# A change to a kernel

A Trainium2 kernel in raw Bass. Each change is traced through the code before it is run; then its result is given, and at the end why.

## The inputs

From the reference program:

~~~python
kernel_name = 'mk_decoder_preln_d4_seqx_r4_38baa7'
~~~

The reference program's inputs, by name, type and shape:

~~~text
x: float32 [16, 128, 256]
ctx_768: float32 [16, 128, 192]
L0_attn_Wq: float32 [256, 256]
L0_attn_bq: float32 [256]
L0_attn_Wk: float32 [256, 256]
L0_attn_bk: float32 [256]
L0_attn_Wv: float32 [256, 256]
L0_attn_bv: float32 [256]
L0_attn_Wo: float32 [256, 256]
L0_attn_bo: float32 [256]
L0_xattn_Wq: float32 [256, 256]
L0_xattn_bq: float32 [256]
L0_xattn_Wk: float32 [192, 256]
L0_xattn_bk: float32 [256]
L0_xattn_Wv: float32 [192, 256]
L0_xattn_bv: float32 [256]
L0_xattn_Wo: float32 [256, 256]
L0_xattn_bo: float32 [256]
L0_xattn_ln_gamma: float32 [256]
L0_xattn_ln_beta: float32 [256]
L0_ffn_Wr: float32 [256, 32]
L0_ffn_br: float32 [32]
L0_ffn_Wg_s: float32 [256, 128]
L0_ffn_bg_s: float32 [128]
L0_ffn_Wu_s: float32 [256, 128]
L0_ffn_bu_s: float32 [128]
L0_ffn_Wd_s: float32 [128, 256]
L0_ffn_bd_s: float32 [256]
L0_ffn_Wg: float32 [32, 256, 128]
L0_ffn_bg: float32 [32, 128]
L0_ffn_Wu: float32 [32, 256, 128]
L0_ffn_bu: float32 [32, 128]
L0_ffn_Wd: float32 [32, 128, 256]
L0_ffn_bd: float32 [32, 256]
L1_attn_W_q: float32 [256, 256]
L1_attn_W_k: float32 [256, 256]
L1_attn_W_v: float32 [256, 256]
L1_attn_W_o: float32 [256, 256]
L1_attn_centers: float32 [16, 64, 16]
L1_attn_log_scales: float32 [16, 64]
L1_attn_amplitudes: float32 [16, 64]
L1_xattn_Wq: float32 [256, 1024]
L1_xattn_Wk: float32 [192, 1024]
L1_xattn_Wv: float32 [192, 1024]
L1_xattn_Wo: float32 [1024, 256]
L1_xattn_bo: float32 [256]
L1_ffn_w_gate: float32 [1024, 256]
L1_ffn_w_up: float32 [1024, 256]
L1_ffn_w_down: float32 [256, 1024]
L2_attn_norm_w: float32 [256]
L2_attn_out_w_blk: float32 [256, 512]
L2_attn_out_b_blk: float32 [256]
L2_attn_f_in_w: float32 [1288, 256]
L2_attn_f_conv_w: float32 [768, 4]
L2_attn_f_conv_b: float32 [768]
L2_attn_f_dt_bias: float32 [8]
L2_attn_f_A_log: float32 [8]
L2_attn_f_D: float32 [8]
L2_attn_f_gnorm_w: float32 [512]
L2_attn_f_out_w: float32 [256, 512]
L2_attn_b_in_w: float32 [1288, 256]
L2_attn_b_conv_w: float32 [768, 4]
L2_attn_b_conv_b: float32 [768]
L2_attn_b_dt_bias: float32 [8]
L2_attn_b_A_log: float32 [8]
L2_attn_b_D: float32 [8]
L2_attn_b_gnorm_w: float32 [512]
L2_attn_b_out_w: float32 [256, 512]
L2_xattn_Wq: float32 [256, 512]
L2_xattn_Wk: float32 [192, 512]
L2_xattn_Wv: float32 [192, 512]
L2_xattn_Wout: float32 [512, 256]
L2_xattn_bout: float32 [256]
L2_ffn_Wg: float32 [256, 8]
L2_ffn_W1: float32 [8, 256, 512]
L2_ffn_W2: float32 [8, 512, 256]
L3_attn_proj_w: float32 [256, 256]
L3_attn_proj_b: float32 [256]
L3_attn_wq: float32 [16, 16, 16]
L3_attn_wk: float32 [16, 16, 16]
L3_xattn_Wq: float32 [256, 512]
L3_xattn_Wk: float32 [192, 512]
L3_xattn_Wv: float32 [192, 512]
L3_xattn_Wo: float32 [512, 256]
L3_xattn_bo: float32 [256]
L3_ffn_W_fc: float32 [1024, 256]
L3_ffn_b_fc: float32 [1024]
L3_ffn_A_fc: float32 [16, 256]
L3_ffn_B_fc: float32 [1024, 16]
L3_ffn_W_proj: float32 [256, 1024]
L3_ffn_b_proj: float32 [256]
L3_ffn_A_proj: float32 [16, 1024]
L3_ffn_B_proj: float32 [256, 16]
~~~

## The kernel

This version passes the check below. Parts that the changes do not touch are left out, as marked.

~~~python
from contextlib import ExitStack, contextmanager
from itertools import count
import numpy as np
import concourse.bass as bass
from concourse import mybir
F32 = mybir.dt.float32
BF16 = mybir.dt.bfloat16
I32 = mybir.dt.int32
ALU = mybir.AluOpType
ACT = mybir.ActivationFunctionType
AX = mybir.AxisListType
P = 128
# ... lines 13 to 17 left out
GT = GROUP * SEQ
TOKENS = BATCH * SEQ
PAD = 32
# ... lines 21 to 24 left out
def sl(i, n=P):
    return slice(i * n, (i + 1) * n)
# ... lines 27 to 31 left out
def phase(k, title, signals):
    nc = k.nc
    mine, other = k.banks[k.turn], k.banks[1 - k.turn]
    k.turn = 1 - k.turn
    k.count += 1
    with ExitStack() as stack:
        sems = {}
        for number, name in zip(mine, signals.split()):
            sems[name] = stack.enter_context(nc.semaphore(f"{title}{k.count}_{name}", num=number))
        with nc.Block() as block:
            @block.sync
            def _(sp):
                sp.sem_clear(range(other[0], other[-1] + 1))
            yield block, sems
# ... lines 46 to 74 left out
        def _(pe):
            merged(pe, "tensor")
        @block.vector
        def _(dve):
            merged(dve, "vector")
        @block.scalar
        def _(act):
            merged(act, "scalar")
        @block.gpsimd
        def _(pool):
            merged(pool, "gpsimd")
        @block.sync
        def _(sp):
            merged(sp, "sync")
class Link:
    def __init__(self, engine, sem):
        self.engine, self.sem, self.count = engine, sem, 0
    def __call__(self, instruction):
        instruction.then_inc(self.sem, 1)
        self.count += 1
        self.engine.wait_ge(self.sem, self.count)
def load_part(pairs):
    part = Part("load", "loaded")
    @part.sync
    def _(sp, s):
        for dst, src in pairs:
            sp.dma_start(dst, src).then_inc(s["loaded"], 16)
        sp.wait_ge(s["loaded"], 16 * len(pairs))
        yield
# ... lines 104 to 110 left out
    for _, _, _, engine, _ in jobs:
        place.append((engine, counts[engine]))
        counts[engine] += 1
    part = Part(title, "product_ready act_took dve_took")
    def bank(n):
        rows, columns = jobs[n][:2]
        return k.ps[0:rows, banks[n % B], 0:columns]
    @part.tensor
    def _(pe, s):
        for n, job in enumerate(jobs):
            if n >= B:
                engine, at = place[n - B]
                pe.wait_ge(s[f"{engine}_took"], at + 1)
            job[2](nc, bank(n)).then_inc(s["product_ready"], 1)
            yield
    @part.scalar
    def _(act, s):
        for n, job in enumerate(jobs):
            yield
            if job[3] == "act":
                act.wait_ge(s["product_ready"], n + 1)
                job[4](nc, "act", bank(n)).then_inc(s["act_took"], 1)
    @part.vector
    def _(dve, s):
        for n, job in enumerate(jobs):
            yield
            if job[3] == "dve":
                dve.wait_ge(s["product_ready"], n + 1)
                job[4](nc, "dve", bank(n)).then_inc(s["dve_took"], 1)
# ... lines 140 to 152 left out
        for i, block in enumerate(blocks):
# ... lines 154 to 174 left out
def feature_jobs(dst, weights, source, rows, width, bias=None, n0=0):
# ... lines 176 to 181 left out
def token_pairs(k, source, rows, j, weights, columns, bias=None):
# ... lines 183 to 196 left out
        last = nc.vector.bn_stats(k.stats[:, j, :], source(j))
    link(last)
    for j in range(GROUP):
        last = nc.vector.bn_aggr(k.moments[:, j, :], k.stats[:, j, :])
# ... lines 201 to 208 left out
    part = Part("norm", "step measured rooted normed turned")
# ... lines 210 to 212 left out
    def _(dve, s):
        row_stats(k, dve, Link(dve, s["step"]), source, s["measured"])
        yield
        dve.wait_ge(s["rooted"], 1)
        for j in range(GROUP):
            nc.vector.tensor_scalar(k.normed[:, j, :], source(j), k.moments[:, j, 0:1], k.rstd[:, j:j + 1],
                                    ALU.subtract, ALU.mult).then_inc(s["normed"], 1)
        yield
        dve.wait_ge(s["turned"], GROUP)
        nc.vector.tensor_copy(dst(1), k.ps[:, banks[1], :])
        if all_tokens is not None:
            nc.vector.tensor_copy(all_tokens[:, 1, bass.ds(g * GT, GT)], k.ps[:, banks[1], :])
        yield
    @part.tensor
    def _(pe, s):
        for j in range(GROUP):
            pe.wait_ge(s["normed"], j + 1)
            for kt in range(KD):
                last = nc.tensor.transpose(k.ps[:, banks[kt], sl(j)], k.normed[:, j, sl(kt)], k.ident[:, :])
            last.then_inc(s["turned"], 1)
            yield
    @part.scalar
    def _(act, s):
        row_rstd(k, act, s["measured"], s["rooted"])
        yield
        act.wait_ge(s["turned"], GROUP)
        nc.scalar.activation(dst(0), k.ps[:, banks[0], :], ACT.Copy)
        if all_tokens is not None:
            nc.scalar.activation(all_tokens[:, 0, bass.ds(g * GT, GT)], k.ps[:, banks[0], :], ACT.Copy)
        yield
# ... lines 243 to 297 left out
        def _(dve, s):
            nc.vector.memset(minus[:, :, :], -10000.0)
            nc.vector.memset(k.zeros[:, :], 0.0)
            for half in range(2):
                nc.vector.memset(v[half][:, :, :, :, :], 0.0)
            yield
# ... lines 304 to 337 left out
            def _(sp):
                for rows in k.routed:
                    tiles = rows.shape[0] // P
                    sp.dma_start(rows.rearrange("(i p) d -> p i d", p=P), k.zeros[:, :].unsqueeze(1).broadcast_to([P, tiles, DIM])).then_inc(k.zeroed, 16)
# ... lines 342 to 571 left out
def cross_attention(k, layer, heads, wo_name, bo_name):
    nc = k.nc
    W = heads * 64
    T = W // P
    PB = heads // 8
    SPG = GROUP * PB
    PAIRS = GROUPS * SPG
# ... lines 579 to 843 left out
def l0_xattn(k):
# ... lines 845 to 848 left out
    with ExitStack() as stack:
# ... lines 850 to 915 left out
        with phase(k, "attention", names) as (block, s_):
# ... lines 917 to 922 left out
            def _(sp):
                for dst, src in loads:
                    sp.dma_start(dst, src).then_inc(s_["loaded"], 16)
# ... lines 926 to 1017 left out
            def _(dve):
# ... lines 1019 to 1040 left out
                        v_.tensor_tensor(whole.rearrange("p a d -> p (a d)"), job_bank, bqk[:, :], ALU.add).then_inc(s_["dve_took"], 1)
# ... lines 1042 to 1061 left out
                def add_y(b):
# ... lines 1063 to 1067 left out
                    row = y[g % 2][:, j, :]
# ... lines 1069 to 1095 left out
                def normalise_y(g):
                    for j in range(GROUP):
                        row = y[g % 2][:, j, :]
# ... lines 1099 to 1221 left out
def l0_ffn(k):
# ... lines 1223 to 1236 left out
    with ExitStack() as stack:
# ... lines 1238 to 1242 left out
        rows = sb(k, stack, "rows", [P, BATCH, DIM])
# ... lines 1244 to 1246 left out
        affinity, rest = sb(k, stack, "affinity", [P, 8, E]), sb(k, stack, "rest", [P, 8, E])
# ... lines 1248 to 1250 left out
        which, which_now = sb(k, stack, "which", [P, 8, TOP], mybir.dt.uint32), sb(k, stack, "which_now", [P, 8 * TOP])
# ... lines 1252 to 1258 left out
        before = sb(k, stack, "before", [P, P])
# ... lines 1260 to 1317 left out
        with phase(k, "experts", names) as (block, s), ExitStack() as more:
# ... lines 1319 to 1370 left out
            def _(pe):
                expert_of = {}
                def make(job):
# ... lines 1374 to 1407 left out
                    last.then_inc(s["made"], 1)
# ... lines 1409 to 1412 left out
                def turn(m):
# ... lines 1414 to 1416 left out
                    if m % BATCHED == 0:
                        count = min(BATCHED, ALL - m)
                        _, values = nc.values_load_multi_w_load_instructions(
# ... lines 1420 to 1468 left out
            def _(act):
                def root(part):
                    act.wait_ge(s["measured"], part + 1)
                    tiles = (slice(0, GROUP), slice(GROUP, BATCH))[part]
                    nc.scalar.activation(rstd[:, tiles], rstd[:, tiles], ACT.Sqrt).then_inc(s["rooted"], 1)
                def take_job(job):
# ... lines 1475 to 1487 left out
                    nc.scalar.activation(out, source, function).then_inc(s["act_took"], 1)
# ... lines 1489 to 1510 left out
            def _(dve):
                v = nc.vector
                link = Link(dve, s["step"])
                def norm(part):
# ... lines 1515 to 1523 left out
                    v.reciprocal(rstd[:, both], rstd[:, both]).then_inc(s["measured"], 1)
                    dve.wait_ge(s["rooted"], part + 1)
                    for t in tiles:
                        v.tensor_scalar(rows[:, t, :], k.x[:, t, :], moments[:, t, 0:1], rstd[:, t:t + 1], ALU.subtract, ALU.mult).then_inc(s["normed"], 1)
# ... lines 1528 to 1544 left out
                def mark(g):
                    T = SIZES[g]
# ... lines 1547 to 1555 left out
                    v.tensor_scalar(mine[:, 0:E * T].rearrange("p (e t) -> p t e", e=E), rest[:, 0:T, :], 0.0, None, ALU.is_lt).then_inc(s["marked"], 1)
# ... lines 1557 to 1567 left out
                def rank(g):
                    T = SIZES[g]
# ... lines 1570 to 1584 left out
                    v.tensor_tensor(mine_slots, mine_slots, within, ALU.add).then_inc(s["dve_took"], 1)
# ... lines 1586 to 1595 left out
                def own(g):
# ... lines 1597 to 1599 left out
                    v.scalar_tensor_tensor(one_hot[:, BEGIN[g]:BEGIN[g] + count], tile_number[:, 0:count], k.ps[0:3 * E, 0, P:P + 1],
                                           behind[:, 0:count], ALU.is_ge, ALU.subtract).then_inc(s["dve_took"], 1)
                    job_made(dve, ("own", g))
                    v.tensor_scalar(owner[0:1, BEGIN[g]:BEGIN[g] + count], k.ps[0:1, 0, 256:256 + count], float(E - 1), None, ALU.min).then_inc(s["dve_took"], 1)
# ... lines 1604 to 1654 left out
def l2_ffn(k):
# ... lines 1656 to 1658 left out
    M = INNER // P
# ... lines 1660 to 1664 left out
    with ExitStack() as stack:
        wg, a = weights(k, stack, n + "Wg", KD, E)
        experts = sb(k, stack, "experts", [P, E, COLS])
        rows = sb(k, stack, "rows", [P, BATCH, DIM])
# ... lines 1669 to 1677 left out
        same, earlier, before, inner, order = (sb(k, stack, m, [P, P]) for m in ("same", "earlier", "before", "inner", "order"))
# ... lines 1679 to 1714 left out
        with phase(k, "route", names) as (block, s), ExitStack() as more:
# ... lines 1716 to 1735 left out
            def _(pool):
                pool.wait_ge(s["normed"], BATCH)
                pool.wait_ge(s["indexed"], 1)
                for t in range(BATCH):
                    nc.gpsimd.indirect_dma_start(rows_dram[:, :], bass.IndirectOffsetOnAxis(index[:, t:t + 1], 0), rows[:, t, :], None).then_inc(k.scattered[3], 16)
                for r in range(4):
                    pool.wait_ge(s[f"wrote{r}"], 16 * len(range(r, TILES, 4)))
                pool.wait_ge(k.scattered[3], 16 * BATCH)
                for t in range(BATCH):
                    nc.gpsimd.indirect_dma_start(rows[:, t, :], None, back_dram[:, :], bass.IndirectOffsetOnAxis(index[:, t:t + 1], 0)).then_inc(k.gathered[2 + t // 4], 16)
            @block.tensor
            def _(pe):
# ... lines 1748 to 1778 left out
                nc.tensor.matmul(total_bank, k.ones[:, :], mine[:, :], start=True, stop=True).then_inc(s["ranked"], 1)
# ... lines 1780 to 1825 left out
            def _(act):
                act.wait_ge(s["measured"], 1)
                nc.scalar.activation(rstd[:, :], rstd[:, :], ACT.Sqrt).then_inc(s["rooted"], 1)
# ... lines 1829 to 1834 left out
                nc.scalar.activation(probs[:, :], probs[:, :], ACT.Exp).then_inc(s["exped"], 1)
# ... lines 1836 to 1843 left out
            def _(dve):
# ... lines 1845 to 1853 left out
                v.reciprocal(rstd[:, :], rstd[:, :]).then_inc(s["measured"], 1)
                dve.wait_ge(s["rooted"], 1)
                for t in range(BATCH):
                    v.tensor_scalar(rows[:, t, :], k.x[:, t, :], moments[:, t, 0:1], rstd[:, t:t + 1], ALU.subtract, ALU.mult).then_inc(s["normed"], 1)
# ... lines 1858 to 1861 left out
                v.tensor_tensor(by_token(probs), logits, to_all(peak), ALU.subtract).then_inc(s["shifted"], 1)
                dve.wait_ge(s["exped"], 1)
# ... lines 1864 to 1878 left out
                v.tensor_tensor_scan(places[:, :], k.ones[:, :], tied[:, :], 0.0, ALU.mult, ALU.add).then_inc(s["settled"], 1)
# ... lines 1880 to 1938 left out
def l3_ffn(k):
    nc = k.nc
    INNER, RANK = 1024, 16
    M = INNER // P
    n = "L3_ffn_"
    with ExitStack() as stack:
# ... lines 1945 to 1954 left out
        row_ = sb(k, stack, "row", [1, 4])
        for which, w in enumerate((wf, wp)):
            flat = w[:, :, :]
            peak, step, inverse = size[:, which, 0:1], size[:, which, 1:2], size[:, which, 2:3]
            with phase(k, "round", "step peaked turned maxed spread") as (block, s):
# ... lines 1960 to 1974 left out
                def _(pe):
                    pe.wait_ge(s["peaked"], 1)
                    nc.tensor.transpose(k.ps[0:1, 0, 0:P], peak, k.ident[:, :]).then_inc(s["turned"], 1)
                    pe.wait_ge(s["maxed"], 1)
                    nc.tensor.matmul(k.ps[:, 1, 0:1], k.ones[0:1, 0:P], row_[:, 1:2], start=True, stop=True).then_inc(s["spread"], 1)
# ... lines 1980 to 1994 left out
def l1_attn(k):
    nc = k.nc
    H, D, C = 16, 16, 64
    PAIRS, T, R = H // 2, 2, 4
    VW, PW = D + 1, 2 * D
    n = "L1_attn_"
    with ExitStack() as stack:
# ... lines 2002 to 2005 left out
        centers, where = sb(k, stack, "centers", [P, T, P]), sb(k, stack, "where", [P, T, P])
        key_centers, key_where = sb(k, stack, "key_centers", [P, T, P]), sb(k, stack, "key_where", [P, T, P])
        scales, amplitude, shift = (sb(k, stack, m, [P, PAIRS]) for m in ("scales", "amplitude", "shift"))
        key_scales = sb(k, stack, "key_scales", [P, PAIRS, P])
        shift_parts, ones = sb(k, stack, "shift_parts", [P, PAIRS, P], BF16), sb(k, stack, "ones", [P, P], BF16)
        xT = k.xT
        qT, kT, q2, k2 = ([sb(k, stack, m, [P, T, GT]) for _ in range(2)] for m in ("qT", "kT", "q2", "k2"))
        values = [sb(k, stack, "values", [P, GROUP, H, VW]) for _ in range(2)]
        near_q, near_k = (sb(k, stack, m, [P, PAIRS, GT]) for m in ("near_q", "near_k"))
        pooled, sums = sb(k, stack, "pooled", [P, GROUP, PAIRS, PW]), sb(k, stack, "sums", [P, GROUP, PAIRS, PW])
        share, oT = sb(k, stack, "share", [P, T, GT]), sb(k, stack, "oT", [P, T, GT])
        loads = a + b + c + d + [(centers[:, :, :], k.w[n + "centers"]), (where[:, :, :], k.w[n + "where"]),
# ... lines 2018 to 2078 stand in the diff
            for i, kind in enumerate(("k", "k", "q", "q")):
                if here:
                    work.append(("round", kind, g, i % 2))
                if i == 2 and 0 <= g - 1:
                    work += [("project", g - 1, j) for j in range(GROUP)]
                if there:
                    work += [[("q", g + 1, 0)], [("q", g + 1, 1)], [("k", g + 1, 0)], [("k", g + 1, 1)]][i]
            if here:
                work += [("pool", g, j) for j in range(GROUP)]
            if there:
                work += [("v", g + 1, j) for j in range(GROUP)]
            if 0 <= g + 2 < GROUPS:
                work += [("x", g + 2, kt) for kt in range(KD)]
            if here:
                work += [(kind, g, t) for t in range(T) for kind in ("sum", "mix")]
            return work
        SLOTS = range(-2, GROUPS + 1)
        JOBS = [w for g in SLOTS for w in slot_work(g) if w[0] != "round"]
        ROUNDS = [w for g in SLOTS for w in slot_work(g) if w[0] == "round"]
        TAKEN_BY = {"x": ("act",), "q": ("act",), "k": ("act",)}
        COPIES = [w for w in JOBS if w[0] in "qk"]
        def takers(job):
# ... lines 2101 to 2107 stand in the diff
            def job_taken(engine, job):
                for by in takers(job):
                    engine.wait_ge(s[f"{by}_took"], sum(by in takers(j) for j in JOBS[:JOBS.index(job) + 1]))
            def round_done(engine, name, work):
                engine.wait_ge(s[name], R * (ROUNDS.index(work) + 1))
            @block.tensor
            def _(pe):
                def measure(work):
                    _, kind, g, t = work
                    at = ROUNDS.index(work)
                    if at:
                        round_done(pe, "exped", ROUNDS[at - 1])
                    pe.wait_ge(s["squared"], COPIES.index((kind, g, T - 1)) + 1)
                    if kind == "k":
                        for r in range(R):
# ... lines 2123 to 2137 left out
                    last.then_inc(s["rounds"], 1)
                def make(job):
# ... lines 2140 to 2155 left out
                    elif kind == "pool":
# ... lines 2157 to 2159 left out
                        for p in range(PAIRS):
                            last = nc.tensor.matmul(out[:, sl(p, 2 * VW)], near_k[:, p, sl(i)],
                                                    values[g % 2][:, i, sl(p, 2), :].rearrange("p h d -> p (h d)"), start=True, stop=True)
                    elif kind == "project":
                        if i == 0:
                            job_taken(pe, ("mix", g, T - 1))
                        for t in range(T):
                            last = nc.tensor.matmul(out[:, 0:DIM], oT[:, t, sl(i)], wo[:, t, :], start=t == 0, stop=t == T - 1)
                    else:
                        if kind == "sum" and i == 0:
                            round_done(pe, "capped", ("round", "q", g, T - 1))
                            job_taken(pe, ("pool", g, GROUP - 1))
                        table = sums if kind == "sum" else pooled
                        for j in range(GROUP):
                            for r in range(R):
# ... lines 2175 to 2183 stand in the diff
            @block.scalar
            def _(act):
                def raise_round(work):
                    _, kind, g, t = work
                    act.wait_ge(s["rounds"], ROUNDS.index(work) + 1)
                    if g:
                        job_made(act, ("pool", g - 1, GROUP - 1) if kind == "k" else ("mix", g - 1, T - 1))
                    for b in range(R):
                        p = R * t + b
                        if kind == "k":
                            done = nc.scalar.activation(near_k[:, p, :], k.ps[:, b, :], ACT.Exp)
                        else:
                            done = nc.scalar.activation(near_q[:, p, :], k.ps[:, b, :], ACT.Exp, bias=shift[:, p:p + 1], scale=scales[:, p:p + 1])
                        done.then_inc(s["exped"], 1)
                def take(job):
                    kind, g, i = job
                    job_made(act, job)
                    if kind == "x":
# ... lines 2202 to 2207 stand in the diff
                            raise_round(work)
                        elif "act" in takers(work):
                            if work[0] == "x" and work[2] == 0:
                                act.wait_ge(s["measured"], work[1] + 1)
                                nc.scalar.activation(k.rstd[:, :], k.rstd[:, :], ACT.Sqrt).then_inc(s["rooted"], 1)
                            take(work)
            @block.vector
# ... lines 2215 to 2220 stand in the diff
                    for half in range(2):
                        dve.wait_ge(s["exped"], R * at + 2 * half + 2)
                        tile = (near_k if kind == "k" else near_q)[:, R * t + 2 * half:R * t + 2 * half + 2, :]
                        v.tensor_scalar(tile, tile, 1.0, None, ALU.min).then_inc(s["capped"], 2)
                def row(g, j):
                    return k.x[:, GROUP * g + j, :]
                def measure(g):
                    for j in range(GROUP):
                        last = v.bn_stats(k.stats[:, j, :], row(g, j))
                    link(last)
                    for j in range(GROUP):
                        last = v.bn_aggr(k.moments[:, j, :], k.stats[:, j, :])
                    link(last)
                    if g:
                        dve.wait_ge(s["rooted"], g)
                    link(v.tensor_scalar(k.rstd[:, :], k.moments[:, :, 1], LN_EPS, None, ALU.add))
                    v.reciprocal(k.rstd[:, :], k.rstd[:, :]).then_inc(s["measured"], 1)
                def norm(g):
                    dve.wait_ge(s["rooted"], g + 1)
                    if g:
                        job_made(dve, ("x", g - 1, KD - 1))
                    for j in range(GROUP):
                        last = v.tensor_scalar(k.normed[:, j, :], row(g, j), k.moments[:, j, 0:1], k.rstd[:, j:j + 1], ALU.subtract, ALU.mult)
                    last.then_inc(s["normed"], 1)
                def take(job):
# ... lines 2246 to 2250 left out
                    elif kind == "project":
                        last = v.tensor_tensor(row(g, i), source[:, 0:DIM], row(g, i), ALU.add)
                    elif kind == "pool":
                        for side in range(2):
                            rows = sl(side, C)
                            found = source[rows, 0:2 * VW * PAIRS].rearrange("p (a d) -> p a d", d=2 * VW)
                            by = amplitude[rows, :].unsqueeze(2).broadcast_to([C, PAIRS, D])
                            v.tensor_tensor(pooled[rows, i, :, sl(side, D)], found[:, :, VW * side:VW * side + D], by, ALU.mult)
                            last = v.tensor_tensor(sums[rows, i, :, sl(side, D)],
                                                   found[:, :, VW * side + D:VW * side + VW].broadcast_to([C, PAIRS, D]), by, ALU.mult)
                    elif kind == "sum":
                        last = v.tensor_scalar(share[:, i, :], source, 1e-6, None, ALU.add)
                    else:
                        link(v.reciprocal(share[:, i, :], share[:, i, :]))
                        last = v.tensor_tensor(oT[:, i, :], source, share[:, i, :], ALU.mult)
# ... lines 2266 to 2284 stand in the diff
                    rows, found = (qT, q2) if kind == "q" else (kT, k2)
                    nc.gpsimd.tensor_tensor(found[g % 2][:, i, :], rows[g % 2][:, i, :], rows[g % 2][:, i, :], ALU.mult).then_inc(s["squared"], 1)
def l1_ffn(k):
    nc = k.nc
    INNER = 1024
    M = INNER // P
    n = "L1_ffn_"
    with ExitStack() as stack:
        wg, a = weights(k, stack, n + "w_gate", KD, INNER)
        wu, b = weights(k, stack, n + "w_up", KD, INNER)
# ... lines 2295 to 2298 left out
        rows = sb(k, stack, "rows", [P, GROUP, INNER])
# ... lines 2300 to 2306 left out
        with phase(k, "ternary", "step summed spread") as (block, s):
            @block.vector
            def _(dve):
# ... lines 2310 to 2314 left out
                last.then_inc(s["summed"], 1)
# ... lines 2316 to 2323 left out
            def _(pe):
                pe.wait_ge(s["summed"], 1)
                nc.tensor.matmul(k.ps[:, 0, 0:3], k.ones[:, :], size[:, :, 0], start=True, stop=True).then_inc(s["spread"], 1)
# ... lines 2327 to 2344 left out
        def norm(g):
# ... lines 2346 to 2349 left out
            def _(dve, s):
                link = Link(dve, s["step"])
                row_stats(k, dve, link, source, s["measured"])
                yield
                dve.wait_ge(s["rooted"], 1)
                for j in range(GROUP):
                    last = nc.vector.tensor_scalar(k.normed[:, j, :], source(j), k.moments[:, j, 0:1], k.rstd[:, j:j + 1],
                                                   ALU.subtract, ALU.mult)
                link(last)
                round_rows(dve, link, k.normed, DIM, factor)
                yield
            @part.scalar
            def _(act, s):
                row_rstd(k, act, s["measured"], s["rooted"])
                yield
            return part
        def group(g, more):
            gemm_phase(k, "turn", turn_jobs(DIM))
            with phase(k, "up", "gated upped silued multiplied") as (block, s):
                units = [(j, c) for j in range(GROUP) for c in range(INNER // 512)]
                @block.tensor
                def _(pe):
                    for m, (j, c) in enumerate(units):
                        if m >= 4:
                            pe.wait_ge(s["silued"], m - 3)
                            pe.wait_ge(s["multiplied"], m - 3)
                        for i, sem in enumerate((s["gated"], s["upped"])):
                            for kt in range(KD):
                                last = nc.tensor.matmul(k.ps[:, 4 * i + m % 4, :], roundedT[:, kt, sl(j)],
                                                        ternary[i][:, kt * INNER + c * 512:kt * INNER + (c + 1) * 512],
                                                        start=kt == 0, stop=kt == KD - 1)
                            last.then_inc(sem, 1)
                @block.scalar
                def _(act):
                    for m, (j, c) in enumerate(units):
                        act.wait_ge(s["gated"], m + 1)
                        nc.scalar.activation(gate[:, j, sl(c, 512)], k.ps[:, m % 4, :], ACT.Silu,
                                             scale=factor[:, 0, j:j + 1]).then_inc(s["silued"], 1)
                @block.vector
                def _(dve):
                    for m, (j, c) in enumerate(units):
                        dve.wait_ge(s["upped"], m + 1)
                        dve.wait_ge(s["silued"], m + 1)
                        nc.vector.scalar_tensor_tensor(rows[:, j, sl(c, 512)], k.ps[:, 4 + m % 4, :], factor[:, 1, j:j + 1],
                                                       gate[:, j, sl(c, 512)], ALU.mult, ALU.mult).then_inc(s["multiplied"], 1)
            with phase(k, "round", "step") as (block, s):
                @block.vector
                def _(dve):
                    round_rows(dve, Link(dve, s["step"]), rows, INNER, down_factor)
# ... lines 2399 to 2409 left out
def l2_attn(k):
    nc = k.nc
    INNER, STATE, HEADS, WIDTH, TAPS = 512, 128, 8, 64, 4
    M, CH = INNER // P, (INNER + 2 * STATE) // P
# ... lines 2414 to 2418 left out
    with ExitStack() as stack:
# ... lines 2420 to 2434 left out
        with ExitStack() as inner:
# ... lines 2436 to 2447 left out
            with phase(k, "rates", "exped") as (block, s):
                @block.scalar
                def _(act):
                    nc.scalar.activation(rate[:, :], rate[:, :], ACT.Exp).then_inc(s["exped"], 1)
                @block.vector
                def _(dve):
                    nc.vector.tensor_copy(select[:, :, :], select32[:, :, :])
                    nc.vector.tensor_copy(ident[:, :], k.ident[:, :])
                    for number, d in enumerate(ways):
                        nc.vector.tensor_copy(dt_w[:, :, sl(number, HEADS)], in_w[d][0][:, :, COLS - HEADS:COLS])
                        for j in range(GROUP):
                            nc.vector.tensor_scalar(masked[d][:, j, :], small[d, "mask"][:, :], 1.0, 1e30, ALU.subtract, ALU.mult)
                    dve.wait_ge(s["exped"], 1)
                    nc.vector.tensor_scalar(rate[:, :], rate[:, :], -1.0, None, ALU.mult)
        xT = [k.xT, sb(k, stack, "xT", [P, KD, GT])]
        normed = sb(k, stack, "normed", [P, GROUP, DIM])
# ... lines 2464 to 2474 left out
        squares = sb(k, stack, "squares", [P, M, GT])
        scale = [sb(k, stack, "scale", [P, GROUP]) for _ in range(2)]
# ... lines 2477 to 2486 left out
        with phase(k, "scan", names) as (block, s):
# ... lines 2488 to 2492 left out
            def _(pe):
# ... lines 2494 to 2509 left out
                def sum_decays(g):
# ... lines 2511 to 2514 left out
                    last.then_inc(s["summed"], 1)
# ... lines 2516 to 2632 left out
            def _(act):
                def raise_rates(g):
# ... lines 2635 to 2637 left out
                    nc.scalar.activation(e[:, :, :, :], e[:, :, :, :], ACT.Exp, scale=-1.0).then_inc(s["exped_e"], 1)
# ... lines 2639 to 2641 left out
                def start(u, m):
                    act.wait_ge(s["entered"], JOBS * u + m + 1)
                    need(act, "skipped", M * (u - 1))
                    nc.scalar.activation(conved[u % 2][:, m, :], k.ps[:, 2 + (JOBS * u + m) % 3, :], ACT.Copy,
                                         scale=small[way(u), "conv_w"][:, m, TAPS - 1:TAPS]).then_inc(s["started"], 1)
# ... lines 2647 to 2650 left out
                def raise_head(u, h):
# ... lines 2652 to 2655 left out
                    last.then_inc(s["exped"], 1)
# ... lines 2657 to 2664 left out
                for u in range(-2, UNITS + 1):
# ... lines 2666 to 2676 left out
                    if is_unit(u - 1):
                        act.wait_ge(s["meant"], u)
                        nc.scalar.activation(scale[(u - 1) % 2][:, :], scale[(u - 1) % 2][:, :], ACT.Sqrt).then_inc(s["scaled"], 1)
                    g = norm_in(u)
                    if g is not None:
                        act.wait_ge(s["measured"], g + 1)
                        nc.scalar.activation(roots[:, :, :], roots[:, :, :], ACT.Sqrt).then_inc(s["rooted"], 1)
# ... lines 2684 to 2691 left out
                    if g is not None:
                        for kt in range(KD):
                            act.wait_ge(s["turned_x"], KD * g + kt + 1)
                            nc.scalar.activation(xT[g % 2][:, kt, :], k.ps[:, kt, :], ACT.Copy, scale=norm_w[:, kt:kt + 1]).then_inc(s["took_x"], 1)
            @block.gpsimd
            def _(pool):
                g_ = nc.gpsimd
                for u in range(-2, UNITS + 1):
                    if is_unit(u):
                        for h in range(HEADS):
                            if h == 0:
                                pool.wait_ge(s["took_pairs"], u + 1)
                            pool.wait_ge(s["exped"], HEADS * u + h + 1)
# ... lines 2705 to 2715 left out
                    if is_unit(u):
                        for m in range(M):
# ... lines 2718 to 2723 left out
                            g_.tensor_tensor(squares[:, m, :], y[u % 2][:, m, :], y[u % 2][:, m, :], ALU.mult).then_inc(s["squared"], 1)
            @block.vector
            def _(dve):
# ... lines 2727 to 2735 left out
                def tap(u, m):
# ... lines 2737 to 2739 left out
                    for number in range(TAPS - 1):
                        shift = TAPS - 1 - number
# ... lines 2742 to 2748 left out
                def measure(g):
# ... lines 2750 to 2760 left out
                    v.reciprocal(roots[:, 1, :], roots[:, 1, :]).then_inc(s["measured"], 1)
                def norm(g):
                    dve.wait_ge(s["rooted"], g + 1)
                    need(dve, "biased", g)
                    for j in range(GROUP):
                        last = v.tensor_scalar(k.normed[:, j, :], k.x[:, GROUP * g + j, :], k.moments[:, j, 0:1], roots[:, 0, j:j + 1],
                                               ALU.subtract, ALU.mult)
                    last.then_inc(s["normed_x"], 1)
                    dve.wait_ge(s["normed_x"], g + 1)
                    need(dve, "turned_x", KD * g)
                    for j in range(GROUP):
                        last = v.tensor_scalar(normed[:, j, :], k.normed[:, j, :], roots[:, 1, j:j + 1], None, ALU.mult)
                    last.then_inc(s["normed"], 1)
# ... lines 2774 to 2798 left out
                def split(g):
                    dve.wait_ge(s["summed"], g + 1)
# ... lines 2801 to 2810 left out
                def mean(u):
# ... lines 2812 to 2815 left out
                    v.reciprocal(scale[u % 2][:, :], scale[u % 2][:, :]).then_inc(s["meant"], 1)
# ... lines 2817 to 2820 left out
                def add(u, j):
# ... lines 2822 to 2826 left out
                    v.scalar_tensor_tensor(x, k.ps[:, j % 2, 0:DIM], scale[u % 2][:, j:j + 1], x, ALU.mult, ALU.add).then_inc(s["added"], 1)
# ... lines 2828 to 2854 left out
def l3_attn(k):
    nc = k.nc
    H, D = 16, 16
    QT = TOKENS // P
# ... lines 2859 to 2861 left out
    VW = D + 1
# ... lines 2863 to 2866 left out
    with ExitStack() as stack:
        values = sb(k, stack, "values", [P, QT, H, VW])
# ... lines 2869 to 2871 left out
        with ExitStack() as inner:
# ... lines 2873 to 2884 left out
            with phase(k, "split", names) as (block, s):
                @block.sync
                def _(sp):
                    for dst, src in loads:
                        sp.dma_start(dst, src).then_inc(s["loaded"], 16)
                    for g in range(GROUPS):
                        for part, ready in enumerate((s["first"], s["second"], s["third"])):
                            for i in range(2 * KD):
                                sp.wait_ge(ready, 2 * KD * g + i + 1)
                                row0 = ((i // KD) * 3 + part) * DIM + (i % KD) * P
                                sp.dma_start(parts_dram[row0:row0 + P, sl(g, GT)], parts[g % 2][:, part, i, :]).then_inc(s[f"stored{g % 2}"], 16)
                    for turn in range(2):
                        sp.wait_ge(s[f"stored{turn}"], 16 * 3 * 2 * KD * GROUPS // 2)
# ... lines 2898 to 2943 left out
                def _(dve):
                    link = Link(dve, s["step"])
                    v = nc.vector
                    def normalise(g):
                        dve.wait_ge(s["rooted"], g + 1)
                        if g >= 1:
                            dve.wait_ge(s["xturned"], g)
                        for j in range(GROUP):
                            v.tensor_scalar(k.normed[:, j, :], rows_of_x(g, j), k.moments[:, j, 0:1], k.rstd[:, j:j + 1],
                                            ALU.subtract, ALU.mult).then_inc(s["normed"], 1)
# ... lines 2954 to 2958 left out
                    def subtract(g, i):
# ... lines 2960 to 3028 left out
                def _(pool):
                    for i in range(3):
                        nc.gpsimd.memset(keys[i][ROWS:P, :], 1.0).then_inc(s["lined"], 1)
                    pool.wait_ge(s["lined"], 3)
                    for g in range(GROUPS):
                        for i in range(2 * KD):
                            pool.wait_ge(s["second"], 2 * KD * g + i + 1)
                            nc.gpsimd.tensor_tensor(parts[g % 2][:, 2, i, :], left[g % 2][:, i, :], parts[g % 2][:, 1, i, :],
                                                    ALU.subtract).then_inc(s["third"], 1)
        RING, SPAN, LEAD = 16, 2 * QT, 48
        SB, PB = 3, 4
        HALVES = 2 * H
        TOTAL = HALVES * SPAN
# ... lines 3042 to 3048 left out
        sums, fresh = sb(k, stack, "sums", [P, 4, 2, VW]), sb(k, stack, "fresh", [P, 4, 2, D])
        share = sb(k, stack, "share", [P, 4, 2])
        mixed_bank = k.ps[:, 7, :]
        steps = range(-LEAD, TOTAL + SPAN)
# ... lines 3053 to 3074 left out
        with phase(k, "heads", names) as (block, s):
            loaded = [s[f"loaded{i}"] for i in range(3)]
            @block.sync
            def _(sp):
                for h in range(H):
                    if h >= 3:
                        sp.wait_ge(s["scored"], 2 * SPAN * (h - 2))
                    for side, (dst, order) in enumerate(((queries[h % 3], Q_PARTS), (keys[h % 3], K_PARTS))):
                        for block_, part in enumerate(order):
                            row0 = (side * 3 + part) * DIM + h * D
                            sp.dma_start(dst[sl(block_, D), :], parts_dram[row0:row0 + D, :]).then_inc(loaded[h % 3], 16)
# ... lines 3086 to 3203 left out
            def _(pool):
# ... lines 3205 to 3212 left out
                def part(r):
# ... lines 3214 to 3216 left out
                    m, rest, out = peak[:, r % 2, :], left[:, r % 2, :], peak_parts[:, r % 2, :, :]
# ... lines 3218 to 3226 left out
                    g_.tensor_tensor(sums[:, :, :, :], unturned[:, :, 0:2, 0:VW], unturned[:, :, 2:4, 0:VW], ALU.add).then_inc(s["summed"], 1)
# ... lines 3228 to 3245 left out
def lay_out_rest(i, w):
# ... lines 3247 to 3285 left out
    blocks, where = np.zeros((P, 2, P), np.float32), np.zeros((P, 2, P), np.float32)
    for h in range(16):
        rows = sl(h % 8, 16)
# ... lines 3289 to 3339 left out
        k.ps = stack.enter_context(nc.psum_tensor("ps", [P, 8, 512], F32))
# ... lines 3341 to 3350 left out
        k.normed = sb(k, stack, "normed", [P, GROUP, DIM])
        k.ident = sb(k, stack, "ident", [P, P])
        k.ones = sb(k, stack, "ones", [P, P])
# ... lines 3354 to 3362 left out
            def _(sp):
                sp.dma_start(out.rearrange("b t d -> t b d"), k.x[:, :, :]).then_inc(s["stored"], 16)
                sp.wait_ge(s["stored"], 16)
# ... lines 3366 to 3372 left out
def row(b):
# ... lines 3374 to 3410 left out
~~~

## The check

Each version is built for the chip and then run in the instruction-level simulator with its race detector on. The run must end, and the outputs must be finite and agree with the reference within bounds. A version can fail by a data race, a semaphore race, a deadlock, NaN or inf, wrong values, a read of memory that it has not written, or a refusal by the build. The simulator fills memory that was never written with NaN and refuses most reads of bytes that still belong to an earlier tile.

## Change 1, to the kernel above

~~~diff
--- before.py
+++ after.py
@@ -2018,61 +2018,9 @@
                                  (scales[:, :], k.w[n + "log_scales"]), (amplitude[:, :], k.w[n + "amplitudes"]),
                                  (key_scales[:, :, :], k.w[n + "key_scales"])]
         load_phase(k, loads)
-        with phase(k, "centers", "step exped squared summed cleared") as (block, s):
-            squares = near_q[:, 0, 0:T * P].rearrange("p (t c) -> p t c", t=T)
-            rest = near_k[:, 0:2, :].rearrange("p a (b c) -> p (a b) c", b=R)
-            @block.vector
-            def _(dve):
-                link = Link(dve, s["step"])
-                v = nc.vector
-                v.tensor_tensor(squares, centers[:, :, :], centers[:, :, :], ALU.mult).then_inc(s["squared"], 1)
-                v.memset(ones[:, :], 1.0)
-                v.memset(shift_parts[:, :, :], 0.0)
-                for t in range(2):
-                    v.memset(values[t][:, :, :, :], 1.0)
-                v.memset(pooled[:, :, :, :], 0.0)
-                v.memset(sums[:, :, :, :], 0.0)
-                link(v.tensor_tensor(amplitude[:, :], amplitude[:, :], amplitude[:, :], ALU.mult))
-                dve.wait_ge(s["exped"], 2)
-                for tile in (scales[:, :], key_scales[:, :, :]):
-                    link(v.tensor_scalar(tile, tile, 1e-3, None, ALU.max))
-                    link(v.tensor_tensor(tile, tile, tile, ALU.mult))
-                    link(v.reciprocal(tile, tile))
-                    link(v.tensor_scalar(tile, tile, -0.5, None, ALU.mult))
-                v.tensor_scalar(centers[:, :, :], centers[:, :, :], -2.0, None, ALU.mult)
-                dve.wait_ge(s["summed"], 1)
-                link(v.tensor_tensor(shift[:, :].rearrange("p (t r) -> p r t", t=T), k.ps[:, 0:R, 0:T],
-                                     scales[:, :].rearrange("p (t r) -> p r t", t=T), ALU.mult))
-                for t in range(T):
-                    for r in range(R):
-                        rows = sl(r, PAD)
-                        v.tensor_tensor(key_centers[rows, t, :], centers[rows, t, :], key_scales[rows, R * t + r, :], ALU.mult)
-                        last = v.tensor_tensor(key_where[rows, t, :], where[rows, t, :], key_scales[rows, R * t + r, :], ALU.mult)
-                link(last)
-                for t in range(T):
-                    half = slice(R * t, R * t + R)
-                    last = v.tensor_tensor(key_scales[:, half, :], k.ps[:, R:2 * R, sl(t)], key_scales[:, half, :], ALU.mult)
-                link(last)
-                for part in range(3):
-                    row = slice(PAD * part, PAD * part + 1)
-                    link(v.tensor_copy(shift_parts[row, :, :], key_scales[row, :, :]))
-                    for _ in range(part):
-                        link(v.tensor_tensor(rest[row, :, :], key_scales[row, :, :], shift_parts[row, :, :], ALU.subtract))
-                        link(v.tensor_copy(shift_parts[row, :, :], rest[row, :, :]))
-                        link(v.tensor_copy(key_scales[row, :, :], rest[row, :, :]))
-            @block.scalar
-            def _(act):
-                nc.scalar.activation(scales[:, :], scales[:, :], ACT.Exp).then_inc(s["exped"], 1)
-                nc.scalar.activation(key_scales[:, :, :], key_scales[:, :, :], ACT.Exp).then_inc(s["exped"], 1)
-            @block.tensor
-            def _(pe):
-                pe.wait_ge(s["squared"], 1)
-                for t in range(T):
-                    for r in range(R):
-                        rows = sl(r, PAD)
-                        nc.tensor.matmul(k.ps[:, r, t:t + 1], squares[rows, t, :], k.ones[rows, 0:1], start=True, stop=True)
-                        last = nc.tensor.matmul(k.ps[:, R + r, sl(t)], k.ones[rows, :], squares[rows, t, :], start=True, stop=True)
-                last.then_inc(s["summed"], 1)
+        squares = near_q[:, 0, 0:T * P].rearrange("p (t c) -> p t c", t=T)
+        rest = near_k[:, 0:2, :].rearrange("p a (b c) -> p (a b) c", b=R)
+        lengths, key_lengths = k.ps[:, 0:R, 0:T], k.ps[:, 0:R, P:P + T * P].rearrange("p r (t c) -> p r t c", t=T)
         def slot_work(g):
             here, there = 0 <= g < GROUPS, 0 <= g + 1 < GROUPS
             work = []
@@ -2101,7 +2049,7 @@
             return TAKEN_BY.get(job[0], ("dve",))
         def bank(job):
             return k.ps[:, 4 + JOBS.index(job) % 4, :]
-        names = "measured rooted normed squared made act_took dve_took rounds exped capped step"
+        names = "squared_centers summed exped_scales prepared cleared measured rooted normed squared made act_took dve_took rounds exped capped step"
         with phase(k, "affinity", names) as (block, s):
             def job_made(engine, job):
                 engine.wait_ge(s["made"], JOBS.index(job) + 1)
@@ -2175,9 +2123,18 @@
                                 last = nc.tensor.matmul(out[sl(r, PAD), sl(j)], table[:, j, R * i + r, :], near_q[:, R * i + r, sl(j)],
                                                         start=True, stop=True)
                     last.then_inc(s["made"], 1)
+                pe.wait_ge(s["squared_centers"], 1)
+                for t in range(T):
+                    for r in range(R):
+                        rows = sl(r, PAD)
+                        nc.tensor.matmul(lengths[:, r, t:t + 1], squares[rows, t, :], k.ones[rows, 0:1], start=True, stop=True)
+                        last = nc.tensor.matmul(key_lengths[:, r, t, :], k.ones[rows, :], squares[rows, t, :], start=True, stop=True)
+                last.then_inc(s["summed"], 1)
                 for g in SLOTS:
                     for work in slot_work(g):
                         if work[0] == "round":
+                            if work == ROUNDS[0]:
+                                pe.wait_ge(s["prepared"], 1)
                             measure(work)
                         else:
                             make(work)
@@ -2202,6 +2159,8 @@
                         nc.scalar.activation(xT[:, i, :], bank(job), ACT.Copy).then_inc(s["act_took"], 1)
                     else:
                         nc.scalar.activation((qT if kind == "q" else kT)[g % 2][:, i, :], bank(job), ACT.Copy).then_inc(s["act_took"], 1)
+                nc.scalar.activation(scales[:, :], scales[:, :], ACT.Exp, scale=-2.0).then_inc(s["exped_scales"], 1)
+                nc.scalar.activation(key_scales[:, :, :], key_scales[:, :, :], ACT.Exp, scale=-2.0).then_inc(s["exped_scales"], 1)
                 for g in SLOTS:
                     for work in slot_work(g):
                         if work[0] == "round":
@@ -2215,6 +2174,32 @@
             def _(dve):
                 v = nc.vector
                 link = Link(dve, s["step"])
+                def prepare():
+                    v.memset(ones[:, :], 0.0)
+                    for row in (0, 64, 96):
+                        last = v.memset(ones[row:row + 1, :], 1.0)
+                    link(v.tensor_tensor(amplitude[:, :], amplitude[:, :], amplitude[:, :], ALU.mult))
+                    dve.wait_ge(s["exped_scales"], 2)
+                    v.tensor_scalar(scales[:, :], scales[:, :], 1e6, -0.5, ALU.min, ALU.mult)
+                    v.tensor_scalar(centers[:, :, :], centers[:, :, :], -2.0, None, ALU.mult)
+                    link(v.tensor_scalar(key_scales[:, :, :], key_scales[:, :, :], 1e6, -0.5, ALU.min, ALU.mult))
+                    for t in range(T):
+                        for r in range(R):
+                            rows = sl(r, PAD)
+                            v.tensor_tensor(key_centers[rows, t, :], centers[rows, t, :], key_scales[rows, R * t + r, :], ALU.mult)
+                            last = v.tensor_tensor(key_where[rows, t, :], where[rows, t, :], key_scales[rows, R * t + r, :], ALU.mult)
+                    dve.wait_ge(s["summed"], 1)
+                    v.tensor_tensor(shift[:, :].rearrange("p (t r) -> p r t", t=T), lengths, scales[:, :].rearrange("p (t r) -> p r t", t=T), ALU.mult)
+                    link(last)
+                    for t in range(T):
+                        half = slice(R * t, R * t + R)
+                        last = v.tensor_tensor(key_scales[:, half, :], key_lengths[:, :, t, :], key_scales[:, half, :], ALU.mult)
+                    link(last)
+                    link(v.tensor_copy(shift_parts[:, :, :], key_scales[:, :, :]))
+                    link(v.tensor_tensor(rest[:, :, :], key_scales[:, :, :], shift_parts[:, :, :], ALU.subtract))
+                    link(v.tensor_copy(shift_parts[64:P, :, :], rest[64:P, :, :]))
+                    link(v.tensor_tensor(key_scales[96:P, :, :], rest[96:P, :, :], shift_parts[96:P, :, :], ALU.subtract))
+                    v.tensor_copy(shift_parts[96:P, :, :], key_scales[96:P, :, :]).then_inc(s["prepared"], 1)
                 def cap(work):
                     _, kind, g, t = work
                     at = ROUNDS.index(work)
@@ -2266,19 +2251,29 @@
                     last.then_inc(s["dve_took"], 1)
                     if kind == "sum":
                         job_taken(dve, job)
+                v.tensor_tensor(squares, centers[:, :, :], centers[:, :, :], ALU.mult).then_inc(s["squared_centers"], 1)
                 for g in SLOTS:
                     later = g + 2 if 0 <= g + 2 < GROUPS else None
+                    steps = [] if later is None else [norm, measure]
                     for work in slot_work(g):
+                        if len(steps) == 2 and work[0] in ("pool", "v", "x"):
+                            steps.pop()(later)
+                        if len(steps) == 1 and work[0] in ("v", "x"):
+                            steps.pop()(later)
                         if work[0] == "round":
                             cap(work)
-                        elif work[0] == "x":
-                            if work[2] == 0:
-                                measure(later)
-                                norm(later)
+                        elif work[0] == "x" and work == ("x", 0, 0):
+                            prepare()
                         elif "dve" in takers(work):
+                            if work == ("v", 0, 0):
+                                dve.wait_ge(s["cleared"], 4)
                             take(work)
             @block.gpsimd
             def _(pool):
+                for t in range(2):
+                    nc.gpsimd.memset(values[t][:, :, :, :], 1.0).then_inc(s["cleared"], 1)
+                nc.gpsimd.memset(pooled[:, :, :, :], 0.0).then_inc(s["cleared"], 1)
+                nc.gpsimd.memset(sums[:, :, :, :], 0.0).then_inc(s["cleared"], 1)
                 for job in COPIES:
                     kind, g, i = job
                     job_taken(pool, job)
~~~

### Trace

1. Hunks in order.
- Hunk 1 drops phase "centers" and its semaphores. `squares` (over near_q) and `rest` (over near_k) stay as views. `lengths` becomes banks 0-3, columns 0:2, and `key_lengths` banks 0-3, columns 128:384.
- Hunk 2 gives "affinity" five more names: squared_centers, summed, exped_scales, prepared, cleared.
- Hunk 3 moves the PE length matmuls ahead of the slots and adds a wait on prepared before ROUNDS[0].
- Hunk 4 adds two ACT exps with scale -2.
- Hunk 5 adds DVE `prepare()`, touching ones, amplitude, scales, centers, key_scales, key_centers, key_where, shift, shift_parts and rest.
- Hunk 6 adds the DVE square of centers, moves measure/norm within the slot, calls prepare at ("x",0,0), and moves four memsets to Pool.

2. Names. The list has 16 entries and `zip(mine, ...)` would drop any excess. The bank sizes are left out. Phase "scan" uses s["..."] keys entered, started, exped, exped_e, summed, meant, scaled, measured, rooted, turned_x, took_x, took_pairs, squared, normed_x, normed, added and more, at least 16. At most that hints at one bank's size. Removing one phase flips the parity of later phases, and each phase still clears `other`, whichever it is. Nothing printed breaks here.

3. PSUM writes. For r, lhsT and rhs start at partition 32r and the output is bank r only, so no two row tiles share a bank. Does `start=True` on column 1 or on key_lengths destroy column 0? By the Trainium skill's PSUM page first_mm clears bits, not data, and no group here accumulates. Columns 0:2 and 128:384 are disjoint and fit in 512. Closed.

4. Bank conflict. DVE reads banks 0-3 after `dve.wait_ge(s["summed"], 1)`. PE's jobs meanwhile use `4 + JOBS.index(job) % 4`. PE next writes banks 0-3 in measure(ROUNDS[0]), after `pe.wait_ge(s["prepared"], 1)`. prepared comes from the last DVE copy, later than both PSUM reads in the FIFO. Closed.

5. Aliases. squares: the DVE write is followed by squared_centers, then PE reads. ACT first writes near_q in a q round after `rounds`, which PE posts after those matmuls. rest: DVE is finished with it at prepared; ACT writes near_k only after the first `rounds`, which needs prepared. Both close.

6. DVE reads after writes in prepare. scales, centers and key_scales are scaled in that order, and the link on the third also covers the first two in the strict FIFO. key_centers reads centers and key_scales after that link. The shift product reads scales (covered) and lengths (summed). `link(last)` comes after shift was issued, but `last` is the final key_where: the increment goes on an older instruction, and the wait stands later in the stream. Count and wait still match. The next loop reads key_scales (linked long before) and overwrites it after key_where's read is complete. Every step of the shift_parts chain is linked, and the last carries prepared.

7. Does anything need shift, which has no link of its own? ACT reads it in q rounds, after PE's `rounds`, after prepared, which sits on a later DVE instruction. Closed.

8. ones: memset 0 over all, then rows 0, 64, 96 to 1.0 with no wait between. This is a write after a write on one engine. The Trainium skill calls the queue strict FIFO and has the next op start after the pipe drains; its stale cases are reads. Order holds for the bytes; how the race detector sees it is not printed, a small residue. The starts 0, 64, 96 are quadrant starts.

9. Values. Old: max(exp(l), 1e-3), squared, inverted, times -0.5. New: min(exp(-2l), 1e6) * -0.5, the same. Old parts stood at rows 0, 32, 64 with all-one ones and zeros elsewhere. New: row 0 keeps bf16(x); row 64 holds bf16(x - b0); row 96 first gets that too, then key_scales[96:] = rest - part and part = bf16 of that. With ones nonzero only on 0, 64, 96, the sum is the same three parts. Is key_scales equal across partitions? The old code already took parts from three different rows of it, and key_lengths is broadcast by k.ones. The consuming matmul is in left-out lines; whether it spans all 128 rows is not printed, though both tiles have 128 and were fully initialised before.

10. Operand rules. Slice 96:128 starts both SBUF inputs in the same quadrant. tensor_scalar with min, mult uses two immediates. DVE has one PSUM input in each product. key_lengths[:, :, t, :] is [P, 4, 128], matching key_scales[:, half, :]. Legal.

11. Startup order. Slot -2: works are ("x",0,0) and ("x",0,1). DVE: square, measure(0), norm(0), prepare. norm(0) waits rooted 1; ACT does its two exps, then waits measured 1 and roots. PE has the length matmuls ahead of x, needing only squared_centers. prepare waits exped_scales 2 and summed 1, both independent of later DVE work. ("x",0,1) has only act as taker, so DVE skips it. No cycle.

12. Slot -1. Works: q, q, k, k of group 0, then v(0,j), x(1,kt). DVE runs measure(1) and norm(1) before v(0,0). norm(1) waits rooted 2, which ACT gives at x(1,0) before taking it; ACT's earlier works there are q and k only. PE needs v(0,0) taken for bank 6 (job 10), but ACT's sqrt precedes that take's wait. No cycle.

13. Slot 0, a middle slot. DVE caps four rounds, runs measure(2) before pool(0,0), takes the pools, then norm(2) before v(1,0). ACT reaches x(2,0) after rounds and q/k copies, all made by PE before any pool job. rooted 3 therefore needs no v(1,j) take. norm(2)'s wait on ("x",1,1) is from slot -1. The last slots have later None, an empty `steps` and no x. k.rstd is rewritten only after `rooted` g; k.moments is read and written by DVE alone.

14. Project in slot g writes rows of group g-1, while measure(g+2) reads another group; both are on DVE. Closed.

15. Memsets on Pool. values, pooled and sums are SBUF, legal there. DVE's first write to any of them is v(0,0), behind `dve.wait_ge(s["cleared"], 4)`; all four increments are Pool's. PE reads values' ones column after v's dve_took, hence after cleared. Pool posts them before its COPIES loop, which waits only on job takes. Closed.

16. centers is doubled in place while PE reads squares, a different buffer; q rounds read it after prepared. ACT's in-place exps are followed by DVE's wait for 2.

17. No fault was found. The riskiest new access is ACT's first write of near_k over `rest` and PE's first round in banks 0-3; `pe.wait_ge(s["prepared"], 1)` closes both. What remains is the unprinted matmul and bank sizes and the unsynchronised ones memsets. The forecast is a pass.

Verdict before the run: it passes the check (chance of passing: 82 in 100).

### Result

The version failed with a data race.

~~~text
RaceCondition: Single-core race (core 0)
WRITE(ones_133) without proper synchronization with prior op WRITE(ones_133) which is DVE instruction #1706, but this WRITE is only synchronized with DVE instructions through #1701.
Prior Instruction I-20716 : DVE Memset out=[dt.uint32@ones_133_set:[[64, 128], [1, 64]]] mode=Const constant=0 
Current Instruction I-20717 : DVE Memset out=[dt.bfloat16@ones_133_set:[[128, 1], [1, 128]]] mode=Const constant=16256 
~~~

## Trying a fix

The message names two DVE memsets of ones. #1706 clears the tile with `v.memset(ones[:, :], 0.0)`; the next, writing bf16 1.0 to one partition's 128 columns, is the first row of the loop `for row in (0, 64, 96)`. It is synchronized only through #1701, because change 1 put no wait between them. Step 8 of the trace saw this pair but let issue order stand for completion. The old code wrote ones once. The row memsets overlap the clear and need its completion. One link on the clear supplies that for all three rows, which are disjoint from each other. In the rest of `prepare`, the overlapping rewrites of shift_parts and key_scales already have links between them.

~~~diff
--- before.py
+++ after.py
@@ -2176,5 +2176,5 @@
                 link = Link(dve, s["step"])
                 def prepare():
-                    v.memset(ones[:, :], 0.0)
+                    link(v.memset(ones[:, :], 0.0))
                     for row in (0, 64, 96):
                         last = v.memset(ones[row:row + 1, :], 1.0)
~~~

The link makes DVE wait until the clear is complete before any row is set, so all three overlaps close. Link keeps its own count on step, so later waits move up by one consistently, and the wait depends on no other engine. No space is added. The remaining risk is a fault hidden behind this early stop: the moved norm and measure calls, the three-part sums at rows 0, 64 and 96, or the unprinted matmul that consumes them. Chance of passing: 85 in 100.

The patched version passed the check.

The run confirms that one completion wait on the clear ends the reported race, and the check found no second fault behind it. The patched version was not run on a chip. The patch cures the reported race and undoes no line of the change. It gives up the chance for the first row memset to be issued before the clear completes.

## Why change 1 failed

The deciding rule comes from the message: for this check, two overlapping writes on the Vector engine need a wait or an explicit drain between them, and program order alone does not count. Before the change, a single `v.memset(ones[:, :], 1.0)` filled the tile, so there was no pair to order.

For the chip the case stays open. The Trainium skill's VectorE page describes a drain after each op, yet says that it is no data-visibility fence and that an instruction which is not held starts earlier. Its measured stale cases are reads.

The trace in hindsight. Step 8 found the exact pair, "memset 0 over all, then rows 0, 64, 96 to 1.0 with no wait between", and then closed it with "Order holds for the bytes". It assumed that strict FIFO and the drain order completions, leaving out that page's warnings. It also called the race detector's view "a small residue", although the check counts a data race as a failure.

The printed code showed the discipline: `Link` waits after an instruction whose bytes the same engine touches next. In the same function, overlapping writes to `shift_parts`, first whole and then `[64:P]`, have links between them. The `ones` pair has none.

Step 17 repeated the error by naming `near_k` and the first round as the riskiest access, while listing the `ones` memsets only as a remainder.

To carry over. When a change fills a tile and then overwrites part of it on the same Vector queue, look for a completion wait between the two writes. This checker does not accept queue order for them, and the skill's description of the drain does not close the question.
